# A change to a kernel

A Trainium2 kernel in raw Bass. Each change is traced through the code before it is run; then its result is given, and at the end why.

## The inputs

From the reference program:

~~~python
kernel_name = 'mk_perceiver_d2_seqx_r4_6416e2'
~~~

The reference program's inputs, by name, type and shape:

~~~text
x: float32 [1, 128, 256]
ctx_768: float32 [1, 12544, 192]
L0_xattn_Wq: float32 [256, 256]
L0_xattn_bq: float32 [256]
L0_xattn_Wk: float32 [192, 256]
L0_xattn_bk: float32 [256]
L0_xattn_Wv: float32 [192, 256]
L0_xattn_bv: float32 [256]
L0_xattn_Wo: float32 [256, 256]
L0_xattn_bo: float32 [256]
L0_attn_in_proj_w: float32 [256, 1024]
L0_attn_conv_w: float32 [512, 1, 4]
L0_attn_conv_b: float32 [512]
L0_attn_x_proj_w: float32 [512, 96]
L0_attn_dt_proj_w: float32 [64, 512]
L0_attn_dt_proj_b: float32 [512]
L0_attn_A_log: float32 [512, 16]
L0_attn_D: float32 [512]
L0_attn_out_proj_w: float32 [512, 256]
L0_attn_norm_w: float32 [256]
L0_ffn_Wq: float32 [256, 256]
L0_ffn_bq: float32 [256]
L0_ffn_Wk: float32 [256, 256]
L0_ffn_bk: float32 [256]
L0_ffn_Wv: float32 [256, 256]
L0_ffn_bv: float32 [256]
L0_ffn_Wo: float32 [256, 256]
L0_ffn_bo: float32 [256]
L0_ffn_Wg: float32 [256, 8]
L0_ffn_bg: float32 [8]
L0_ffn_W1: float32 [8, 256, 1024]
L0_ffn_b1: float32 [8, 1024]
L0_ffn_W2: float32 [8, 1024, 256]
L0_ffn_b2: float32 [8, 256]
L1_xattn_q_w: float32 [256, 256]
L1_xattn_q_b: float32 [256]
L1_xattn_kv_w: float32 [192, 512]
L1_xattn_kv_b: float32 [512]
L1_xattn_proj_w: float32 [256, 256]
L1_xattn_proj_b: float32 [256]
L1_attn_Wq: float32 [256, 256]
L1_attn_bq: float32 [256]
L1_attn_lnq_g: float32 [256]
L1_attn_lnq_b: float32 [256]
L1_attn_Wk: float32 [256, 256]
L1_attn_bk: float32 [256]
L1_attn_lnk_g: float32 [256]
L1_attn_lnk_b: float32 [256]
L1_attn_Wv: float32 [256, 256]
L1_attn_bv: float32 [256]
L1_attn_lnv_g: float32 [256]
L1_attn_lnv_b: float32 [256]
L1_attn_Wphi_q: float32 [256, 256]
L1_attn_bphi_q: float32 [256]
L1_attn_Wphi_k: float32 [256, 256]
L1_attn_bphi_k: float32 [256]
L1_attn_lna_g: float32 [256]
L1_attn_lna_b: float32 [256]
L1_attn_W1: float32 [256, 1024]
L1_attn_b1: float32 [1024]
L1_attn_W2: float32 [1024, 256]
L1_attn_b2: float32 [256]
L1_attn_gamma: float32 []
L1_attn_conv_w: float32 [256, 16, 5]
L1_attn_conv_b: float32 [256]
L1_ffn_controller: float32 [256, 16, 4]
L1_ffn_f1: float32 [256, 16, 4, 64]
L1_ffn_f2: float32 [16, 4, 64, 256]
L1_ffn_bias: float32 [16, 4, 64]
~~~

## The kernel

This version passes the check below. Parts that the changes do not touch are left out, as marked.

~~~python
from contextlib import ExitStack
import concourse.bass as bass
from concourse import mybir
ALU = mybir.AluOpType
ACT = mybir.ActivationFunctionType
F32 = mybir.dt.float32
BF16 = mybir.dt.bfloat16
I32 = mybir.dt.int32
AX_X = mybir.AxisListType.X
P = 128
TOK = 128
D = 256
KC = D // P
CTX = 12544
CC = 192
TAIL = CC - P
H = 16
HD = D // H
CK = 896
NCH = CTX // CK
TPC = CK // P
HALF = CK // 2
SLOTS = 6
STACKED = SLOTS * HD
VW = 32
VD = HD + 1
UNITS = 2 * TPC
Q_SPLIT = (0, 1, 2, 0, 1, 0)
K_SPLIT = (0, 0, 0, 1, 1, 2)
CLAMP = 1e4
TAME_LO, TAME_HI = -9800.0, 9900.0
TILES = CTX // P
EARLY = 3
PROJECTION_LOADS = 3
EPS = 1e-5
WARM = (16, 2)
PAIR_OF_ONES = 1.0019378662109375
DI = 512
NB = DI // P
NS = 16
RANK = 64
TAPS = 4
NE = 8
HID = 1024
HB = HID // P
CONV = 5
GR = 16
NG = TOK // GR
ES = 64
EF = 64
PAIRS = ES // 2
KBUFS = 3
VBUFS = 3
A_KST, A_V, A_KTF, A_KP, ARENA, A_GENERAL = 0, 21504, 27216, 29008, 32768, 25088
W_WORDS = 6304
COLS = {}
_n = 0
for _name, _w in (("L0_xattn_bq", KC), ("L0_xattn_bk", KC), ("L1_xattn_q_b", KC), ("L1_xattn_k_b", KC),
                  ("norm_w", KC), ("conv_w", NB * TAPS), ("conv_b", NB), ("dt_b", NB), ("D", NB),
                  ("A_log", NB * NS), ("ffn_bq", KC), ("ffn_bk", KC), ("ffn_b1", NE * HB),
                  ("lconv_b", KC), ("mlp_b1", HB), ("bias", PAIRS)):
    COLS[_name] = (_n, _n + _w)
    _n += _w
NCOLS = _n
ROWS = {}
_n = 0
for _name, _w in (("L0_xattn_bv", D), ("L0_xattn_bo", D), ("L1_xattn_v_b", D), ("L1_xattn_proj_b", D),
                  ("ffn_bv", D), ("ffn_bo", D), ("ffn_bg", NE), ("tie", TOK), ("gamma", 1)):
    ROWS[_name] = (_n, _n + _w)
    _n += _w
NROWS = _n
ROWS1 = {}
_n = 0
for _name, _w in (("bq", D), ("bk", D), ("bv", D), ("lnq_g", D), ("lnk_g", D), ("lnv_g", D),
                  ("lnq_b", D), ("lnk_b", D), ("lnv_b", D), ("bphi_q", D), ("bphi_k", D),
                  ("lna_g", D), ("lna_b", D), ("b2", D)):
    ROWS1[_name] = (_n, _n + _w)
    _n += _w
NROWS1 = _n
STACK = 16 * SLOTS
C_ID, C_BLOCK, C_GROUP, C_HEAD, NCONST = 0, 128, 256, 256 + NG, 256 + NG + 8
def schedule():
    maxima = [step for c in range(NCH) for step in [("b", c, n) for n in range(2 * H)] + [("m", c, 0)]]
    def some(n, c):
        taken = []
        while n and maxima and maxima[0][1] <= c:
            taken.append(maxima.pop(0))
            n -= taken[-1][0] == "b"
        if maxima and maxima[0][0] == "m":
            taken.append(maxima.pop(0))
        return taken
    def score(g):
        return [("s", g // UNITS, g % UNITS), ("e", g // UNITS, g % UNITS)] if g < NCH * UNITS else []
    plan = [("k", 0, 0), ("k", 0, 1), ("k1", 0, 0), ("k", 0, 2), ("k", 0, 3), ("k2", 0, 0), ("k1", 0, 1), ("k2", 0, 1)]
    plan += [("v", 0, n) for n in range(4)] + [("k", 1, n) for n in range(4)] + [("v", 1, n) for n in range(4)]
    plan += [("k1", 1, 0), ("k1", 1, 1), ("k2", 1, 0), ("k2", 1, 1)]
    plan += some(2 * H, 0) + [("row", 0, 0)] + [("k", 2, n) for n in range(2)] + score(0) + [("k", 2, n) for n in range(2, 4)] + score(1)
    values = {0: (0, 1), 2: (2, 3)}
    keys = {5: (0, 1), 7: (2, 3)}
    firsts, seconds = {7: 0, 9: 1}, {10: 0, 11: 1}
    for c in range(NCH):
        per_unit = ((4,) * 8 + (0,) if c == 0 else (1, 3, 1, 3, 3, 1, 3, 1, 3)) + (3, 2, 3, 2, 3)
        for u in range(UNITS):
            if c + 2 < NCH and u in values:
                plan += [("v", c + 2, n) for n in values[u]]
            if c + 3 < NCH and u in keys:
                plan += [("k", c + 3, n) for n in keys[u]]
            plan.append(("pv", c, u))
            if u == UNITS - 1:
                plan.append(("ot", c, 0))
            limit = c + 1 if u < 9 else c + 2
            n = per_unit[u] // 2
            plan += some(n, limit) + score(c * UNITS + u + 2) + some(per_unit[u] - n, limit)
            if u == 4 and c:
                plan.append(("o", c - 1, 0))
            if c == 0 and u < 4:
                plan.append((("k1", 2, 0), ("k1", 2, 1), ("k2", 2, 0), ("k2", 2, 1))[u])
            if c + 3 < NCH and u in firsts:
                plan.append(("k1", c + 3, firsts[u]))
            if c + 3 < NCH and u in seconds:
                plan.append(("k2", c + 3, seconds[u]))
            if c + 1 < NCH and u == 10:
                plan.append(("row", c + 1, 0))
    assert not maxima
    return plan + [("o", NCH - 1, 0)]
def head_of(n):
    return n // 2 % (H // KC) * KC + n // H, n % 2
RING_STEPS = ("row", "v", "o", "b", "k")
RING = 3
SIGNALS = {
    "mamba_pe": ("rmsT_full", "x_dbl_full", "dt_full", "mamba_full"),
    "mamba_act": ("M_std", "M2_std", "A_exp", "res_exp", "xc_exp", "sp_exp", "sp_ln"),
    "mamba_dve": ("M_var", "M_normed", "M2_var", "rms_normed", "rmsT_ready", "A_ready", "conv_ready", "xi_ready",
                  "dr_ready", "bcT_ready", "negabs_ready", "sp_u", "delta_ready", "dtu_ready", "y_ready",
                  "mamba_done"),
    "ffn_pe": ("FxT_full", "Fqk_full", "Fv_full", "Fs_full", "FpT_full", "Fa_full", "FaT_full", "Fo_full",
               "Fx1T_full", "Fg_full", "FgT_full", "Fb2_full"),
    "ffn_act": ("F_std", "FxT_ready", "Fexp_done", "FpT_ready", "Fa_ready", "FaT_ready", "Fx1T_ready",
                "Fgexp_done", "FgT_ready"),
    "ffn_dve": ("F_var", "F_normed", "Fqk_ready", "Fmax_ready", "Fp_ready", "Fx1_ready", "Fgmax_ready",
                "Fg_ready", "ffn_done"),
    "linear_pe": ("GxT_full", "Gqg_full", "GQT_full", "GscT_full", "Gal_full", "GpQT_full", "Gks_full",
                  "GKV_full", "Gnum_full", "GaT_full", "Gconv_full", "Ga2_full", "Ga3T_full", "Gy_full"),
    "linear_act": ("G_std", "GxT_ready", "GQ_std", "GQT_ready", "Gexp_done", "GpQT_ready", "GaT_ready", "GA_std",
                   "Ga3T_ready", "GgT_ready"),
    "linear_dve": ("G_var", "G_normed", "GQ_var", "Gqkv_ready", "Gsc_ready", "GscT_ready", "Gphi_biased",
                   "GalT_ready", "Gphi_ready", "Gpks_ready", "GKV_ready", "Gattn_ready", "GaT2_ready", "GA_var",
                   "GA_normed", "Ga3_ready"),
    "sets_pe": ("SxT_full", "Slog_full", "Sperm_full", "SpT_full", "Sinn_full", "Sy_full"),
    "sets_act": ("S_std", "SxT_ready", "Ssel_ready", "SpT_ready", "Sinter_act"),
    "sets_dve": ("S_var", "S_normed", "perm_ready", "Spd_ready", "Spw_ready", "Sinn_ready", "Sinter_dve"),
}
for _lay in ("L0_", "L1_"):
    SIGNALS[_lay + "pe"] = tuple(_lay + n for n in ("xT_full", "aT_full", "out_full"))
    SIGNALS[_lay + "act"] = tuple(_lay + n for n in ("ln_std", "xT_ready", "aT_ready"))
    SIGNALS[_lay + "dve"] = tuple(_lay + n for n in ("ln_var", "ln_normed", "q_split", "att_ready",
                                                     "attended"))
GROUP_OF = {name: (group, n + 1) for group, names in SIGNALS.items() for n, name in enumerate(names)}
def banks_of(plan):
    out, last = {}, {}
    for step in plan:
        if step[0] in RING_STEPS:
            bank = len(out) % RING
            out[step] = (bank, last.get(bank))
            last[bank] = step
    return out
def build(nc, a, out):
    with ExitStack() as ctx:
        def sb(name, shape, dt=F32):
            return ctx.enter_context(nc.sbuf_tensor(name, shape, dt))
        sems = {}
        def sem(name):
            if name not in sems:
                sems[name] = ctx.enter_context(nc.semaphore(name))
            return sems[name]
        signalled = {}
        def signal(name):
            group, n = GROUP_OF.get(name, (None, 1))
            if group:
                assert signalled.get(group, 0) == n - 1, name
                signalled[group] = n
            return sem(group or name), 1
        def done_of(name):
            group, n = GROUP_OF.get(name, (None, 1))
            return sem(group or name), n
        arena = sb("arena", [P, ARENA])
        warena = sb("warena", [P, W_WORDS])
        cols = sb("cols_sb", [P, NCOLS])
        rows = sb("rows_sb", [P, NROWS])
        consts = sb("consts_sb", [P, NCONST])
        xr = sb("xr", [P, D])
        xn = sb("xn", [P, D])
        xT = sb("xT", [P, KC, TOK])
        wx = sb("wx", [P, 2, 2, D])
        wkv = sb("wkv", [P, 2, 2, D])
        qst = sb("qst", [STACKED + 1, 2, H, TOK], BF16)
        qparts = sb("qparts", [P, 3, KC, TOK], BF16)
        mpart = sb("mpart", [P, 2 * H])
        mneg = sb("mneg", [P, H])
        nmb = sb("nmb", [P, 2, H], BF16)
        nmf = sb("nmf", [P, 2, H])
        mdiff = sb("mdiff", [P, H])
        alpha = sb("alpha", [P, 2, H])
        rowb = sb("rowb", [H, TOK], BF16)
        stats = sb("stats", [P, 3, 6])
        mv = sb("mv", [P, 3, 2])
        var = sb("var", [P, 3])
        std = sb("std", [P, 3])
        rstd = sb("rstd", [P, 3])
        tmp = [sb(f"tmp{i}", [P, D]) for i in range(2)]
        small = sb("small", [P, 64])
        unused = sb("unused", [1, 32])
        wild = sb("wild", [1, 1], I32)
        def af(lo, n):
            return arena[:, lo:lo + n]
        kst = arena[:, A_KST:A_V].bitcast(BF16).rearrange("p (b h k) -> p b h k", b=KBUFS, h=H)
        vv = af(A_V, VBUFS * TPC * H * VD).rearrange("p (b t h d) -> p b t h d", b=VBUFS, t=TPC, h=H)
        ctxt = warena[:, 0:2 * 2 * CK].rearrange("p (b c k) -> p b c k", b=2, c=2)
        ktf = af(A_KTF, 2 * CK)
        kparts = af(A_KP, 3 * CK).bitcast(BF16).rearrange("p (s k) -> p s k", s=3)
        work = sb("work", [P, 3976])
        oacc = work[:, 2048:2048 + H * VW].rearrange("p (h d) -> p h d", h=H)
        ots = work[:, 2560:2560 + 4 * TOK]
        pbuf = work[:, 0:2 * 8 * TOK].rearrange("p (b k) -> p b k", b=2)
        ones = work[0:KBUFS * H, 0:HALF]
        st = ctx.enter_context(nc.psum_tensor("st", [P, 4, 512], F32))
        ot = ctx.enter_context(nc.psum_tensor("ot", [P, 512], F32))
        ring = ctx.enter_context(nc.psum_tensor("ring", [P, RING, 512], F32))
        pb = [st[:, i] for i in range(4)] + [ot[:, :]] + [ring[:, i] for i in range(RING)]
        ident = consts[:, C_ID:C_ID + P]
        blockmask = consts[:, C_BLOCK:C_BLOCK + P]
        groupmask = consts[:, C_GROUP:C_GROUP + NG]
        headmask = consts[:, C_HEAD:C_HEAD + 8]
        def col(name):
            return cols[:, COLS[name][0]:COLS[name][1]]
        def row(name):
            return rows[:, ROWS[name][0]:ROWS[name][1]]
        def row1(name):
            return rows1[:, ROWS1[name][0]:ROWS1[name][1]]
        scratch_bc = nc.dram_tensor("scratch_bc", [2 * NS, TOK], F32).ap()
        def carve(base, shapes):
            views, at = {}, 0
            for name, dims in shapes:
                n = 1
                for d in dims:
                    n *= d
                v = base[:, at:at + n]
                if len(dims) == 2:
                    v = v.rearrange("p (a b) -> p a b", a=dims[0])
                if len(dims) == 3:
                    v = v.rearrange("p (a b c) -> p a b c", a=dims[0], b=dims[1])
                views[name] = v
                at += n
            assert at <= base.shape[1], (at, base.shape)
            return views
        w0 = carve(warena[:, :], (("in_proj", (KC, 2 * DI)), ("x_proj", (NB, RANK + 2 * NS)), ("dt_proj", (DI,)),
                                  ("out_proj", (NB, D)), ("Wq", (KC, D)), ("Wk", (KC, D)), ("Wv", (KC, D)),
                                  ("Wo", (KC, D)), ("Wg", (KC, NE)), ("b2", (D,))))
        w1 = carve(warena[:, :], (("Wq", (KC, D)), ("Wk", (KC, D)), ("Wv", (KC, D)), ("Wphi_q", (KC, D)),
                                  ("Wphi_k", (KC, D)), ("W1", (KC, HID)),
                                  ("conv_w", (KC, CONV, HD)), ("controller", (KC, ES))))
        m_hc = af(EARLY * 4096, 2 * NS * TOK).rearrange("p (b k) -> p b k", b=2)
        m_ = carve(arena[:, 4 * 4096:], (("dA", (2, NS * TOK)), ("dBu", (2, NS * TOK)), ("h", (NS * TOK,)),
                                         ("bc", (2 * NS * TOK,)), ("dr", (TOK,)), ("bcT", (TOK,)),
                                         ("A", (NB * NS,))))
        m2 = carve(arena[:, 4 * 4096 + 14656:], (("xpad", (NB, TOK + TAPS - 1)), ("xi", (NB, TOK)),
                                                       ("sres", (NB, TOK))))
        m3 = carve(work[:, :], tuple((n, (NB, TOK)) for n in ("z", "e", "u", "l", "dtu")))
        ew = [carve(af(4096 * e, 4096), (("W1", (KC, HID)), ("W2", (HB, D)))) for e in range(NE)]
        f_ = carve(work[:, :], (("q", (KC, TOK)), ("k", (KC, TOK)), ("v", (D,)), ("p", (TOK,)),
                                                 ("pT", (TOK,)), ("aT", (KC, TOK)), ("x1", (D,)),
                                                 ("hT", (HB, TOK)), ("hT1", (HB, TOK)), ("g", (NE,)), ("gT", (TOK,)), ("y", (D,))))
        hT2 = [f_["hT"], f_["hT1"]]
        f1 = af(0, KC * ES * EF).rearrange("p (k n) -> p k n", k=KC)
        f2 = af(8192, PAIRS * D).rearrange("p (k n) -> p k n", k=PAIRS)
        wide = af(16384, 2 * PAIRS * 4 * NG)
        spread = wide[:, 0:PAIRS * 4 * NG].rearrange("p (q r) -> p q r", q=PAIRS)
        inner = wide[:, PAIRS * 4 * NG:].rearrange("p (q r) -> p q r", q=PAIRS)
        inter = af(18432, PAIRS // 4 * D).rearrange("p (s d) -> p s d", d=D)
        spreadT = af(24576, PAIRS // 4 * TOK).rearrange("p (s t) -> p s t", t=TOK)
        mlp_w2 = af(16384, HB * D).rearrange("p (k n) -> p k n", k=HB)
        rows1 = af(20480, NROWS1)
        l_ = carve(arena[:, 24576:], (("qkv", (3, D)), ("QT", (2, KC, TOK)), ("phi", (2, D)), ("prod", (D,)),
                                      ("scT", (TOK + 1,)), ("pks", (D,)), ("pk0", (D,)), ("KV", (KC, P)),
                                      ("pQT", (KC, TOK)), ("attn", (D,)), ("aT", (KC, TOK + CONV - 1)),
                                      ("aT2", (KC, TOK)), ("a3", (D,)), ("gT", (HB, TOK)),
                                      ("cw", (KC * CONV, P)), ("mean", (P,)), ("ones", (P,)), ("permT", (TOK,)), ("perm", (ES,)),
                                      ("gmax", (NG,)), ("alpha", (H,)), ("ksum", (D,)), ("den", (H,))))
        g_ = carve(arena[:, 0:A_GENERAL], (("qm", (H, TOK)), ("mb", (H * TOK,)), ("s", (H * TOK,)), ("nan", (H * TOK,)),
                                       ("kT", (KC, P)), ("v", (H, VW)), ("ctx", (2, P)), ("acc", (4 * TOK,)),
                                       ("vsum", (D + 1,)), ("avg", (P,)), ("one", (P,)), ("m", (H,)),
                                       ("oT", (H, VW)), ("use", (D,)), ("keep", (D,)), ("mean", (D,))))
        pdiag = af(20480, ES * NG).rearrange("p (e g) -> p e g", g=NG)
        selT = af(20480 + 512, KC * 512).rearrange("p (k n) -> p k n", k=KC)
        block = ctx.enter_context(nc.Block())
        FREE = {"row": ("row_out", 1), "v": ("v_out", 4), "o": ("o_added", 1), "b": ("b_max", 2 * H), "k": ("k_out", 4)}
        TAILS = (slice(0, TAIL), slice(TAIL, P))
        AHEAD = {"row": 0, "v": 0, "o": 1, "b": 0, "k": 0}
        PLAN = schedule()
        BANKS = banks_of(PLAN)
        @block.sync
        def _(sp):
            def load(dst, src, name):
                sp.dma_start(dst, src).then_inc(sem(name), 16)
            def chunked(w):
                return w.rearrange("(k p) n -> p k n", p=P)
            load(xr[:, :], a["x"], "x_in")
            load(consts[:, :], a["consts"], "const_in")
            load(cols[:, :], a["cols"], "const_in")
            def attention_weights(lay):
                load(wx[:, 0], chunked(a[f"{lay}_wq"]), f"{lay}_wq_in")
                load(wkv[:, 0], a[f"{lay}_wkv"][:, 0:P].rearrange("n p d -> p n d"), f"{lay}_wkv_in")
                for part in range(2):
                    load(wkv[part * TAIL:(part + 1) * TAIL, 1], a[f"{lay}_wkv"][:, P:CC].rearrange("n p d -> p n d"),
                         f"{lay}_wkv_in")
                load(wx[:, 1], chunked(a[f"{lay}_wo"]), f"{lay}_wo_in")
            def load_ctx(lay, par, at):
                load(ctxt[:, par, 0], a["ctxT"][0:P, at:at + CK], f"{lay}_ctx_in{par}")
                for part in range(2):
                    load(ctxt[part * TAIL:(part + 1) * TAIL, par, 1], a["ctxT"][P:CC, at:at + CK],
                         f"{lay}_ctx_in{par}")
            def stack(lay, c):
                b = c % KBUFS
                if c >= KBUFS:
                    sp.wait_ge(sem(f"{lay}_s_full"), (c - KBUFS + 1) * UNITS)
                for m in range(KC):
                    for part in range(3):
                        sp.wait_ge(sem(f"{lay}_k{part + 1}_done"), KC * c + m + 1)
                        for s in range(SLOTS):
                            if K_SPLIT[s] == part:
                                load(kst[s:SLOTS * HD:SLOTS, b].rearrange("l (h m) k -> l h m k", m=KC)[:, :, m],
                                     kparts[:, part, m * CK:(m + 1) * CK], f"{lay}_kst{m}_in")
            def attention_loads(lay, later_weights):
# ... lines 334 to 336 left out
                for s, part in enumerate(Q_SPLIT):
                    load(qst[s:SLOTS * HD:SLOTS, 0].rearrange("l (h m) t -> l h (m t)", m=KC),
                         qparts[:, part].rearrange("p m t -> p (m t)"), f"{lay}_qst_in")
                for c in range(NCH):
                    stack(lay, c)
                    if c + 2 < NCH:
                        sp.wait_ge(sem(f"{lay}_v_full"), 4 * (c + 1))
                        load_ctx(lay, c % 2, (c + 2) * CK)
                sp.wait_ge(sem(f"{lay}_v_full"), 4 * NCH)
                later_weights()
            load_ctx("L0", 0, 0)
            attention_weights("L0")
            load_ctx("L0", 1, CK)
            def weights0():
                load(rows[:, :], a["rows"].partition_broadcast(P), "rows_in")
                for name in ("in_proj", "out_proj", "Wq", "Wk", "Wv", "Wo", "Wg"):
                    load(w0[name], chunked(a["w0_" + name]), "w0_in")
                load(w0["x_proj"], chunked(a["w0_x_proj"]), "w0_in")
                load(w0["dt_proj"][0:RANK], a["w0_dt_proj"], "w0_in")
                load(w0["b2"][0:NE], a["w0_b2"], "w0_in")
# ... lines 357 to 380 left out
            def weights1():
                for name in ("Wq", "Wk", "Wv", "Wphi_q", "Wphi_k", "W1", "controller"):
                    load(w1[name], chunked(a["w1_" + name]), "w1_in")
                load(w1["conv_w"], a["w1_conv_w"].rearrange("(k p) c o -> p k c o", p=P), "w1_in")
# ... lines 385 to 394 left out
        def _(pool):
            def attention(lay):
                def rest(c, m):
                    pool.wait_ge(sem(f"{lay}_k1_done"), KC * c + m + 1)
                    nc.gpsimd.tensor_tensor(ktf[:, m * CK:(m + 1) * CK], ktf[:, m * CK:(m + 1) * CK],
                                            kparts[:, 0, m * CK:(m + 1) * CK], ALU.subtract
                                            ).then_inc(*signal(f"{lay}_r_done"))
                    pool.wait_ge(sem(f"{lay}_r_done"), KC * c + m + 1)
                def third(c, m):
                    pool.wait_ge(sem(f"{lay}_k2_done"), KC * c + m + 1)
                    nc.gpsimd.tensor_tensor(kparts[:, 2, m * CK:(m + 1) * CK], ktf[:, m * CK:(m + 1) * CK],
                                            kparts[:, 1, m * CK:(m + 1) * CK], ALU.subtract
                                            ).then_inc(*signal(f"{lay}_k3_done"))
                    pool.wait_ge(sem(f"{lay}_k3_done"), KC * c + m + 1)
                def split(c):
                    for m in range(KC):
                        rest(c, m)
                    for m in range(KC):
                        third(c, m)
# ... lines 414 to 419 left out
                pool.wait_ge(*done_of(f"{lay}_qst_copied"))
                for c in range(2, NCH):
                    split(c)
            attention("L0")
# ... lines 424 to 426 left out
        def _(pe):
            def mm(o, l, r, start=True, stop=True, **kw):
                return nc.tensor.matmul(o, l, r, start=start, stop=stop, **kw)
            def transpose2(src, bank, ready, done):
                pe.wait_ge(*done_of(ready))
                for k in range(KC):
                    last = nc.tensor.transpose(pb[bank][:, k * P:(k + 1) * P], src[:, k * P:(k + 1) * P], ident)
                last.then_inc(*signal(done))
            def keep_clock(n, bank=4):
                for _ in range(n):
                    mm(pb[bank][:, 0:P], ident, ident)
            def project(bank, lhs, rhs, done, n=KC):
                for k in range(n):
                    last = mm(bank, lhs(k), rhs(k), start=(k == 0), stop=(k == n - 1))
                if done:
                    last.then_inc(*signal(done))
                return last
# ... lines 444 to 479 left out
            def attention(lay):
# ... lines 481 to 489 left out
                for step in PLAN:
# ... lines 491 to 521 left out
                    if kind == "b":
# ... lines 523 to 527 left out
                        mm(ring[:, bank, 0:HALF], qst[0:STACKED, 0, h], kst[0:STACKED, c % KBUFS, h, hf * HALF:(hf + 1) * HALF]
                           ).then_inc(*signal(f"{lay}_b_full"))
                    if kind == "row":
                        pe.wait_ge(sem(f"{lay}_m_done"), c + 1)
                        nc.tensor.transpose(ring[0:H, bank, 0:TOK], nmf[:, c % 2], ident).then_inc(*signal(f"{lay}_row_full"))
                    if kind == "s":
                        if n == 0:
                            pe.wait_ge(sem(f"{lay}_row_in"), 16 * (c + 1))
                            if c == 0:
                                pe.wait_ge(sem(f"{lay}_ones_set"), 2)
                                pe.wait_ge(sem(f"{lay}_ones_in"), 16)
                                pe.wait_ge(*done_of(f"{lay}_qst_copied"))
                        pe.wait_ge(sem(f"{lay}_exp_done"), c * UNITS + n + 1)
                        t, hf = n // 2, n % 2
                        for hh in range(8):
# ... lines 543 to 545 left out
                        last.then_inc(*signal(f"{lay}_s_full"))
                    if kind == "pv":
                        t, hf = n // 2, n % 2
                        if n == 0:
                            pe.wait_ge(sem(f"{lay}_v_out"), 4 * (c + 1))
                            pe.wait_ge(sem(f"{lay}_ot_out"), c + 1)
                        pe.wait_ge(sem(f"{lay}_exp_done"), c * UNITS + n + 3)
                        for hh in range(8):
                            h = 8 * hf + hh
                            g, j = h // 4, h % 4
                            last = mm(ot[32 * j:32 * j + VD, g * TOK:(g + 1) * TOK], vv[:, c % VBUFS, t, h],
                                      pbuf[:, n % 2, hh * TOK:(hh + 1) * TOK], start=(t == 0 and g == 0),
                                      stop=(t == TPC - 1 and g == 3), skip_group_check=True,
                                      tile_position=(0, 32 * j))
                        last.then_inc(*signal(f"{lay}_pv_done"))
# ... lines 561 to 571 left out
            def mamba():
# ... lines 573 to 576 left out
                for n in range(2 * NB):
                    project(pb[n // 4][:, (n % 4) * P:(n % 4 + 1) * P],
                            lambda k: w0["in_proj"][:, k, n * P:(n + 1) * P], lambda k: xT[:, k],
                            "in_proj_full" if n in (NB - 1, 2 * NB - 1) else None)
                keep_clock(30, 6)
                pe.wait_ge(*done_of("xi_ready"))
# ... lines 583 to 600 left out
            def ffn():
# ... lines 602 to 604 left out
                for n, w in enumerate(("Wq", "Wk")):
                    for m in range(KC):
                        project(pb[n][:, m * P:(m + 1) * P], lambda k: w0[w][:, k, m * P:(m + 1) * P],
                                lambda k: xT[:, k], None if (n, m) != (1, 1) else "Fqk_full")
                project(pb[2][:, 0:D], lambda k: xT[:, k], lambda k: w0["Wv"][:, k], "Fv_full")
                pe.wait_ge(*done_of("Fqk_ready"))
# ... lines 611 to 623 left out
                def hidden(e):
                    pe.wait_ge(sem(f"expert_in{e}"), 32)
                    if e >= 2:
                        pe.wait_ge(sem("Fh_dve"), e - 1)
                        pe.wait_ge(sem("Fh_act"), e - 1)
                    for n in range(HB):
                        project(pb[2 * (e % 2) + n // 4][:, (n % 4) * P:(n % 4 + 1) * P],
                                lambda k: ew[e]["W1"][:, k, n * P:(n + 1) * P], lambda k: xT[:, k],
                                "Fh_full" if n % 4 == 3 else None)
                def down(e):
                    pe.wait_ge(sem("Fh_dve"), e + 1)
                    pe.wait_ge(sem("Fh_act"), e + 1)
                    if e >= 2:
                        pe.wait_ge(sem("Fy_added"), e - 1)
                    project(pb[5 + e % 2][:, 0:D], lambda k: hT2[e % 2][:, k], lambda k: ew[e]["W2"][:, k],
                            "Fy_full", HB)
# ... lines 640 to 649 left out
            def linear_attention():
# ... lines 651 to 707 left out
                for n in range(HB):
                    project(pb[n // 4][:, (n % 4) * P:(n % 4 + 1) * P], lambda k: w1["W1"][:, k, n * P:(n + 1) * P],
                            lambda k: xT[:, k], "Gh_full" if n % 4 == 3 else None)
                keep_clock(4)
                pe.wait_ge(*done_of("GgT_ready"))
# ... lines 713 to 771 left out
        def _(act):
            def root(tag, n=1):
                act.wait_ge(*done_of(f"{tag}_var"))
                nc.scalar.activation(std[:, 0:n], var[:, 0:n], ACT.Sqrt).then_inc(*signal(f"{tag}_std"))
            preloads = list(range(unused.shape[1]))
            def preload(func):
                n = preloads.pop(0)
                nc.scalar.activation(unused[:, n:n + 1], ident[0:1, 0:1], func)
            def copy_T(dst, bank, full, ready, n=D):
                act.wait_ge(*done_of(full))
                nc.scalar.copy(dst.rearrange("p k t -> p (k t)"), pb[bank][:, 0:n]).then_inc(*signal(ready))
# ... lines 783 to 795 left out
            def attention(lay, bk):
# ... lines 797 to 799 left out
                for step in PLAN:
# ... lines 801 to 803 left out
                    if kind == "k":
                        m, hf = n // 2, n % 2
                        if n == 0 and c:
                            act.wait_ge(sem(f"{lay}_k3_done"), KC * c)
                        act.wait_ge(sem(f"{lay}_k_full"), 4 * c + n + 1)
                        nc.scalar.activation(ktf[:, m * CK + hf * HALF:m * CK + (hf + 1) * HALF],
                                             ring[:, BANKS[step][0], 0:HALF], ACT.Identity, bias=bk[:, m:m + 1]
                                             ).then_inc(*signal(f"{lay}_k_out"))
                    if kind == "k1":
                        act.wait_ge(sem(f"{lay}_k_out"), 4 * c + 2 * n + 2)
                        if c:
                            act.wait_ge(sem(f"{lay}_kst{n}_in"), STACK * c)
                        nc.scalar.copy(kparts[:, 0, n * CK:(n + 1) * CK], ktf[:, n * CK:(n + 1) * CK]
                                       ).then_inc(*signal(f"{lay}_k1_done"))
                    if kind == "k2":
                        act.wait_ge(sem(f"{lay}_r_done"), KC * c + n + 1)
                        nc.scalar.copy(kparts[:, 1, n * CK:(n + 1) * CK], ktf[:, n * CK:(n + 1) * CK]
                                       ).then_inc(*signal(f"{lay}_k2_done"))
                    if kind == "v":
                        tiles = min(2, TPC - 2 * n)
                        if n == 0 and c >= VBUFS:
                            act.wait_ge(sem(f"{lay}_pv_done"), (c - VBUFS + 1) * UNITS + 2)
                        act.wait_ge(sem(f"{lay}_v_full"), 4 * c + n + 1)
                        nc.scalar.copy(vv[:, c % VBUFS, 2 * n:2 * n + tiles, :, 0:HD],
                                       ring[:, BANKS[step][0], 0:tiles * D].rearrange("p (t h d) -> p t h d", t=tiles, h=H)
                                       ).then_inc(*signal(f"{lay}_v_out"))
                    if kind == "row":
                        act.wait_ge(sem(f"{lay}_row_full"), c + 1)
                        if c:
# ... lines 833 to 837 left out
                    if kind == "e":
                        act.wait_ge(sem(f"{lay}_s_full"), c * UNITS + n + 1)
                        act.wait_ge(sem(f"{lay}_pv_done"), c * UNITS + n + 1)
                        nc.scalar.activation(pbuf[:, n % 2],
                                             st[:, 2 * (n % 2):2 * (n % 2) + 2].rearrange("p b k -> p (b k)"),
                                             ACT.Exp).then_inc(*signal(f"{lay}_exp_done"))
                    if kind == "ot":
                        act.wait_ge(sem(f"{lay}_pv_done"), (c + 1) * UNITS + 2)
                        if c:
                            act.wait_ge(sem(f"{lay}_o_full"), c)
# ... lines 848 to 961 left out
        def _(dve):
            steps = [0]
            def link(ins):
                steps[0] += 1
                ins.then_inc(*signal("dve_step"))
                dve.wait_ge(sem("dve_step"), steps[0])
            V = nc.vector
            def norm(tag, src, dst):
                link(V.bn_stats(stats[:, 0], src))
                link(V.bn_aggr(mv[:, 0], stats[:, 0]))
                V.tensor_scalar(var[:, 0:1], mv[:, 0, 1:2], EPS, None, ALU.add).then_inc(*signal(f"{tag}_var"))
                dve.wait_ge(*done_of(f"{tag}_std"))
                link(V.reciprocal(rstd[:, 0:1], std[:, 0:1]))
                V.tensor_scalar(dst, src, mv[:, 0, 0:1], rstd[:, 0:1], ALU.subtract, ALU.mult).then_inc(*signal(f"{tag}_normed"))
                dve.wait_ge(*done_of(f"{tag}_normed"))
            def general_path():
                tame, nm = small[:, 16:32], nmf[:, (NCH - 1) % 2]
                link(V.tensor_scalar(tame, nm, -TAME_HI, None, ALU.is_gt))
                link(V.scalar_tensor_tensor(out=tame, in0=nm, scalar=-TAME_LO, in1=tame, op0=ALU.is_lt, op1=ALU.mult))
# ... lines 981 to 992 left out
                    def follow(ins):
                        count[0] += 1
                        ins.then_inc(sem("g_step"), 1)
                        dve.wait_ge(sem("g_step"), count[0])
# ... lines 997 to 1045 left out
            def attention(lay, bq, bv, bo):
# ... lines 1047 to 1071 left out
                for step in PLAN:
                    kind, c, n = step
                    if kind == "b":
                        dve.wait_ge(sem(f"{lay}_b_full"), 2 * H * c + n + 1)
                        if n == 0 and c:
                            dve.wait_ge(sem(f"{lay}_mneg"), c)
                        h, hf = head_of(n)
# ... lines 1079 to 1092 left out
                    if kind == "o":
# ... lines 1094 to 1100 left out
                        V.tensor_tensor(oacc[:, :, :], ring[:, BANKS[step][0]].rearrange("p (h d) -> p h d", h=H),
                                        oacc[:, :, :], ALU.add).then_inc(*signal(f"{lay}_o_added"))
                dve.wait_ge(sem(f"{lay}_o_added"), NCH + 1)
                link(V.reciprocal(small[:, 0:H], oacc[:, :, HD]))
                t3 = tmp[0].rearrange("p (h d) -> p h d", h=H)
# ... lines 1106 to 1116 left out
            def sigmoid_of_exp(t):
                link(V.tensor_scalar(t, t, 1.0, None, ALU.add))
                link(V.reciprocal(t, t))
            def mamba():
# ... lines 1121 to 1139 left out
                for t in range(TAPS):
                    for b in range(NB):
                        w = col("conv_w")[:, b * TAPS + t:b * TAPS + t + 1]
                        if t == 0:
                            ins = V.tensor_scalar(m3["z"][:, b], m2["xpad"][:, b, 0:TOK], w,
                                                  col("conv_b")[:, b:b + 1], ALU.mult, ALU.add)
                        else:
                            ins = V.scalar_tensor_tensor(out=m3["z"][:, b], in0=m2["xpad"][:, b, t:t + TOK],
                                                         scalar=w, in1=m3["z"][:, b], op0=ALU.mult, op1=ALU.add)
# ... lines 1149 to 1185 left out
                def inputs(b):
                    V.tensor_tensor(m_["dBu"][:, b % 2].rearrange("p (n t) -> p n t", n=NS),
                                    m3["dtu"][:, b:b + 1].broadcast_to([P, NS, TOK]),
                                    m_["bc"][:, 0:NS * TOK].rearrange("p (n t) -> p n t", n=NS), ALU.mult
                                    ).then_inc(sem("dBu_ready"), 1)
                def gated(b):
                    dve.wait_ge(sem("summed"), b + 1)
                    link(V.scalar_tensor_tensor(out=m3["u"][:, b], in0=m2["xi"][:, b], scalar=col("D")[:, b:b + 1],
                                                in1=pb[2 + 2 * (b % 2)][:, 0:TOK], op0=ALU.mult, op1=ALU.add))
                    link(V.tensor_tensor(m3["u"][:, b], m3["u"][:, b], m2["sres"][:, b], ALU.mult))
# ... lines 1196 to 1218 left out
            def ffn():
# ... lines 1220 to 1225 left out
                dve.wait_ge(*done_of("Fv_full"))
                V.tensor_tensor(f_["v"], pb[2][:, 0:D], row("ffn_bv"), ALU.add)
                dve.wait_ge(*done_of("Fs_full"))
                link(V.reduce_max(small[:, 4:5], pb[3][:, 0:TOK], AX_X))
# ... lines 1230 to 1232 left out
                V.tensor_scalar(f_["p"], f_["p"], small[:, 5:6], None, ALU.mult).then_inc(*signal("Fp_ready"))
                link(V.tensor_tensor(f_["x1"], xn[:, :], row("ffn_bo"), ALU.add))
                dve.wait_ge(*done_of("Fo_full"))
                V.tensor_tensor(f_["x1"], pb[0][:, 0:D], f_["x1"], ALU.add).then_inc(*signal("Fx1_ready"))
                dve.wait_ge(*done_of("Fx1_ready"))
                dve.wait_ge(*done_of("Fg_full"))
                link(V.tensor_tensor(small[:, 8:16], pb[4][:, 0:NE], row("ffn_bg"), ALU.add))
                V.tensor_reduce(small[:, 2:3], small[:, 8:16], AX_X, ALU.max, negate=True).then_inc(*signal("Fgmax_ready"))
                link(V.tensor_tensor(xr[:, :], xr[:, :], f_["x1"], ALU.add))
# ... lines 1242 to 1245 left out
                def hidden(e):
                    dve.wait_ge(sem("Fh_full"), 2 * e + 1)
                    if e >= 2:
                        dve.wait_ge(sem("Fy_full"), e - 1)
                    for n in range(4):
                        ins = V.tensor_scalar(hT2[e % 2][:, n], pb[2 * (e % 2)][:, n * P:(n + 1) * P],
                                              col("ffn_b1")[:, e * HB + n:e * HB + n + 1], 0.0, ALU.add, ALU.max)
                    ins.then_inc(*signal("Fh_dve"))
                def add(e):
                    dve.wait_ge(sem("Fy_full"), e + 1)
                    V.scalar_tensor_tensor(out=xr[:, :], in0=pb[5 + e % 2][:, 0:D], scalar=f_["g"][:, e:e + 1],
                                           in1=xr[:, :], op0=ALU.mult, op1=ALU.add).then_inc(*signal("Fy_added"))
                    dve.wait_ge(sem("Fy_added"), e + 1)
# ... lines 1259 to 1267 left out
            def linear_attention():
# ... lines 1269 to 1347 left out
                for k in range(KC):
                    ins = V.tensor_scalar(l_["aT2"][:, k], pb[7][:, k * P:(k + 1) * P], col("lconv_b")[:, k:k + 1],
                                          row("gamma"), ALU.add, ALU.mult)
                link(ins)
                V.tensor_tensor(l_["aT2"], l_["aT2"], l_["aT"][:, :, 2:2 + TOK], ALU.add).then_inc(*signal("GaT2_ready"))
# ... lines 1353 to 1363 left out
            def sets():
# ... lines 1365 to 1368 left out
                g3 = lambda t: t.rearrange("p (g t) -> p g t", t=GR)
                link(V.tensor_tensor(lg, pb[6][0:ES, 0:TOK], row("tie")[0:ES], ALU.add))
                link(V.reduce_max(l_["gmax"][0:ES], g3(lg), AX_X))
                V.tensor_tensor(g3(l_["permT"][0:ES]), g3(lg),
# ... lines 1373 to 1400 left out
            dve.wait_ge(sem("const_in"), 32)
            attention("L0", col("L0_xattn_bq"), row("L0_xattn_bv"), row("L0_xattn_bo"))
            mamba()
            ffn()
            attention("L1", col("L1_xattn_q_b"), row("L1_xattn_v_b"), row("L1_xattn_proj_b"))
            linear_attention()
            sets()
            V.memset(small[:, 63:64], 0.0).then_inc(*signal("result_ready"))
_ARRAYS = []
def _lay_out(t):
    import numpy as np
    f = {k: np.asarray(v) for k, v in t.items()}
    def per_partition(v):
        return v.reshape(-1, P).T
    def head_last(v):
        return np.moveaxis(v.reshape(v.shape[:-1] + (H // KC, KC, HD)), -3, -1).reshape(v.shape)
# ... lines 1417 to 1436 left out
    rows = {
# ... lines 1438 to 1440 left out
        "tie": np.tile(tie, NG), "gamma": f["L1_attn_gamma"].reshape(1),
# ... lines 1442 to 1473 left out
def kernel(**inputs):
    import concourse.bacc as _bacc
    from concourse.bass_utils import run_bass_kernel_spmd as _run
    nc = _bacc.Bacc("TRN2", target_bir_lowering=False, num_devices=1)
    arrays = _lay_out(inputs)
    aps = {k: nc.dram_tensor(k, v.shape, mybir.dt.from_np(v.dtype), kind="ExternalInput").ap()
           for k, v in arrays.items()}
    out = nc.dram_tensor("result", (TOK, D), F32, kind="ExternalOutput").ap()
    build(nc, aps, out)
    r = _run(nc, [arrays], core_ids=[0])
    return r.results[0]["result"].reshape(1, TOK, D)
~~~

## The check

Each version is built for the chip and then run in the instruction-level simulator with its race detector on. The run must end, and the outputs must be finite and agree with the reference within bounds. A version can fail by a data race, a semaphore race, a deadlock, NaN or inf, wrong values, a read of memory that it has not written, or a refusal by the build. The simulator fills memory that was never written with NaN and refuses most reads of bytes that still belong to an earlier tile.

## Change 1, to the kernel above

~~~diff
--- before.py
+++ after.py
@@ -96,31 +96,32 @@
     plan += [("k1", 1, 0), ("k1", 1, 1), ("k2", 1, 0), ("k2", 1, 1)]
     plan += some(2 * H, 0) + [("row", 0, 0)] + [("k", 2, n) for n in range(2)] + score(0) + [("k", 2, n) for n in range(2, 4)] + score(1)
     values = {0: (0, 1), 2: (2, 3)}
-    keys = {5: (0, 1), 7: (2, 3)}
-    firsts, seconds = {7: 0, 9: 1}, {10: 0, 11: 1}
+    keys = {3: (0, 1), 5: (2, 3)}
     for c in range(NCH):
-        per_unit = ((4,) * 8 + (0,) if c == 0 else (1, 3, 1, 3, 3, 1, 3, 1, 3)) + (3, 2, 3, 2, 3)
-        for u in range(UNITS):
-            if c + 2 < NCH and u in values:
-                plan += [("v", c + 2, n) for n in values[u]]
-            if c + 3 < NCH and u in keys:
-                plan += [("k", c + 3, n) for n in keys[u]]
-            plan.append(("pv", c, u))
-            if u == UNITS - 1:
+        per_pair = ((8, 8, 8, 8, 0) if c == 0 else (4, 4, 4, 4, 3)) + (7, 6)
+        for w in range(UNITS // 2):
+            if w == 5 and c + 1 < NCH:
+                plan.append(("row", c + 1, 0))
+            plan += [("pv", c, 2 * w), ("pv", c, 2 * w + 1)]
+            if w == UNITS // 2 - 1:
                 plan.append(("ot", c, 0))
-            limit = c + 1 if u < 9 else c + 2
-            n = per_unit[u] // 2
-            plan += some(n, limit) + score(c * UNITS + u + 2) + some(per_unit[u] - n, limit)
-            if u == 4 and c:
+            limit = c + 1 if w < 5 else c + 2
+            n = per_pair[w]
+            plan += some(n // 4, limit) + score(c * UNITS + 2 * w + 2) + some(n // 4, limit)
+            plan += score(c * UNITS + 2 * w + 3) + some(n // 4, limit)
+            if w in values and c + 2 < NCH:
+                plan += [("v", c + 2, k) for k in values[w]]
+            if w in keys and c + 3 < NCH:
+                plan += [("k", c + 3, k) for k in keys[w]]
+            plan += some(n - 3 * (n // 4), limit)
+            if w == 1 and c:
                 plan.append(("o", c - 1, 0))
-            if c == 0 and u < 4:
-                plan.append((("k1", 2, 0), ("k1", 2, 1), ("k2", 2, 0), ("k2", 2, 1))[u])
-            if c + 3 < NCH and u in firsts:
-                plan.append(("k1", c + 3, firsts[u]))
-            if c + 3 < NCH and u in seconds:
-                plan.append(("k2", c + 3, seconds[u]))
-            if c + 1 < NCH and u == 10:
-                plan.append(("row", c + 1, 0))
+            if c == 0 and w < 4:
+                plan.append((("k1", 2, 0), ("k1", 2, 1), ("k2", 2, 0), ("k2", 2, 1))[w])
+            if c and w == 0 and c + 2 < NCH:
+                plan.append(("k2", c + 2, 1))
+            if c + 3 < NCH and w >= 4:
+                plan.append((("k1", c + 3, 0), ("k2", c + 3, 0), ("k1", c + 3, 1))[w - 4])
     assert not maxima
     return plan + [("o", NCH - 1, 0)]
 def head_of(n):
~~~

### Trace

1. The hunks, all inside `schedule()`:
   - `keys` moves from `{5, 7}` (unit index) to `{3, 5}` (pair index). `firsts` and `seconds` go.
   - The unit loop becomes a loop over 7 pairs `w`, with `per_pair` in place of `per_unit`. This touches the order of "b"/"m" steps, hence ring banks, `b_full` and `m_done`.
   - `row(c+1)` moves from after unit 10 to the head of pair 5 (`row_full`, `row_in`, `nmf`).
   - Two "pv" steps now stand together before two `score` calls (`ot`, `pbuf`, `st`, `pv_done`, `exp_done`).
   - "v" and "k" steps move behind the scores (ring banks, `ctxt`, `ktf`, `vv`).
   - "o" goes to w=1. "k1"/"k2" of chunk 2 go to w=0..3 of c=0. "k1"/"k2" of chunk c+3 go to w=4..6, with `k2(c+2,1)` at w=0 of the next chunk (`kparts`, `k1_done`, `k2_done`, `r_done`, `k3_done`).

   No shape, buffer or semaphore changes; only the step order that PE, ACT and DVE each walk.

2. Does `assert not maxima` still hold? Chunk 0's 32 "b" steps are taken before the loop by `some(2 * H, 0)`.
   - At c=0, w=0..3 take 8 each as 2+2+2+2, which is 32 with limit chunk 1. The "m" of chunk 1 is popped by the last call of w=3. Pair 4 takes 0. Pairs 5 and 6 take 7 (1+1+1+4) and 6 (1+1+1+3), which is 13 of chunk 2.
   - At c=1, w=0..4 take 4+4+4+4+3 = 19, and 13+19 = 32. "m" follows at w=4.
   - At c=12, the 19 finish chunk 13. At c=13 the list is empty.

   The list drains, so the schedule is built.

3. Is `row(c+1)` after its "m"? "m" of chunk c+1 is taken at w=3 (c=0) or w=4 (c>=1), and the row stands at the head of w=5. PE waits `pe.wait_ge(sem(f"{lay}_m_done"), c + 1)` for an earlier step. The ACT lines 833 to 837 of the row are left out, so nothing is claimed about them.

4. Can the paired pv/score order block itself? The wait constants imply two initial increments on both `exp_done` and `pv_done`. In chunk 0, `pv(0)` waits `exp_done` >= 3, which is e(0); `pv(1)` waits 4, which is e(1). Both scores are emitted before the loop.
   - Then s(2) waits 3 and s(3) waits 4, both already met. e(2) waits `pv_done` >= 3 and `s_full` >= 3.
   - A middle pair, w=3: pv(6), pv(7), s(8) and e(8) with `pv_done` >= 9, which is 2 initial plus pv(0..6). That is earlier in the plan.
   - The last pair, w=6, scores units 14 and 15, which belong to chunk c+1. For the last chunk `score` returns an empty list.

   `pbuf[:, n % 2]` is rewritten by e(n) only after pv(n-2), by that same `pv_done` wait. This part is ordered.

5. "v" steps: v(c+2, 0..1) come at w=0 and 2..3 at w=2. At c=1 these write slot 0 of `vv`, and `v(3,0)` waits `pv_done` >= (3-3+1)*14+2 = 16, i.e. all of chunk 0's pv, emitted earlier. No cycle arises there.

6. The "k" chain next. In the steady state, c=1:
   - w=0 appends `k2(3,1)`.
   - w=3 appends k(4,0), k(4,1).
   - w=4 appends k1(4,0).
   - w=5 appends k(4,2), k(4,3) and then k2(4,0).
   - w=6 appends k1(4,1).
   - c=2, w=0 appends k2(4,1).

   ACT's `k(4,0)` waits `act.wait_ge(sem(f"{lay}_k3_done"), KC * c)`, i.e. 8, which is the whole split of chunk 3. That needs k2(3,1), emitted at w=0 of the same chunk, earlier. GpSimd's `rest(c,1)` precedes `third(c,0)`, but k2(4,0) needs only `r_done` >= 9, given by `rest(4,0)` after k1(4,0). The steady state closes.

7. The first trip differs: chunk 2's k1/k2 are placed by `if c == 0 and w < 4`, one per pair. w=0 gives k1(2,0), w=1 k1(2,1), w=2 k2(2,0), w=3 k2(2,1). At c=0, w=3 the `w in keys` lines also fire, since `keys = {3: (0, 1), ...}` and 0+3 < 14: they append k(3,0) and k(3,1). Which comes first? The `keys` lines stand above the remaining `some(...)` and above the `c == 0 and w < 4` append. The tail of pair 3 is therefore k(3,0), k(3,1), two "b" and the "m", then k2(2,1). In the kernel above, k2(2,1) came at u=3 and k(3,0) at u=5.

8. Does ACT's k(3,0) depend on k2(2,1)? In `if kind == "k":`, with c=3 and n=0, ACT executes `act.wait_ge(sem(f"{lay}_k3_done"), KC * c)`, i.e. `k3_done` >= 6. One increment comes per `third(c, m)`. `stack` counts `KC * c + m + 1` for it too, so 6 is reached only by `third(2,1)`, which `split(2)` issues from `for c in range(2, NCH)`.
   - `third(2,1)` first does `pool.wait_ge(sem(f"{lay}_k2_done"), KC * c + m + 1)`, i.e. `k2_done` >= 6.
   - `k2_done` is incremented by ACT's "k2" step. Before k(3,0) the plan holds k2(0,0), k2(0,1), k2(1,0), k2(1,1), k2(2,0): five.
   - The sixth is k2(2,1), behind k(3,0) on ACT, whose body walks `for step in PLAN:` in order. The Trainium skill's ScalarE queue is strict FIFO, and a blocked wait holds what follows.

9. Could the sixth increment come from elsewhere? Lines 414 to 419, the GpSimd side before `split(2)`, are left out. Yet `k2_done` and `k3_done` are used as exact per-chunk counts by `stack`, by the "k2" step's sibling waits and by `third`. An early extra count would let `stack` copy unwritten parts, so the printed counts give five. ACT lines 801 to 803 are left out too; the printed branches take their kind, c and n from the step in plan order.

10. The cycle: ACT at k(3,0) waits for GpSimd's `third(2,1)`, which waits for ACT's k2(2,1), queued later. PE then stalls: s(8) and s(9) of pair 3 are issued and their e steps precede k(3,0) on ACT, so pv(8), pv(9) of w=4 can run. But s(10)'s exponential e(10) is behind k(3,0), so pv(10) waits for ever. DVE and SP stop behind them. No data value matters, so every schedule meets it, in layer L0's first chunk.

11. Remaining places:
    - `kparts` reuse: k1 waits `kst{n}_in` >= 96*c, and k2 and third follow it through `r_done`, so no overwrite appears.
    - `ctxt` for chunk 3 is loaded after `v_full` >= 8, and v(1) is in the prelude.
    - "o" at w=1 for chunk c-1 follows "ot" of c-1.
    - `banks_of` recomputes ring banks from the new plan and keeps each wait on an earlier step.

    None of these fails before step 10.

12. Weighing: the only fault found is the ACT to GpSimd to ACT cycle at c=0, w=3. It is certain, because it rests on printed in-order waits. Nothing earlier in the plan was found to race. The forecast is a hang in which ACT stands at `k3_done` >= 6 with the count at 5.

Verdict before the run: it deadlocks (chance of passing: 3 in 100).

### Result

The version deadlocked.

~~~text
DeadlockException: Deadlock detected!
simulate(): machine quiescent with 46 timeline(s) still parked — deadlock:
  core 0 I-12264: parked on SemWait { wait: SyncWait { sync_type: semaphore, id: 114, ant_name: Some("L0_k3_done"), wait_mode: sem_ge_imm, wait_value: Some(6), wait_reg: None }, receive_overhead_ns: 4 }
  core 0 I-133: parked on SemWait { wait: SyncWait { sync_type: semaphore, id: 113, ant_name: Some("L0_k2_done"), wait_mode: sem_ge_imm, wait_value: Some(6), wait_reg: None }, receive_overhead_ns: 0 }
  core 0 I-14766: parked on SemWait { wait: SyncWait { sync_type: semaphore, id: 168, ant_name: Some("L0_b_full"), wait_mode: sem_ge_imm, wait_value: Some(64), wait_reg: None }, receive_overhead_ns: 7 }
  core 0 I-1561: parked on SemWait { wait: SyncWait { sync_type: semaphore, id: 166, ant_name: Some("L0_k_out"), wait_mode: sem_ge_imm, wait_value: Some(13), wait_reg: None }, receive_overhead_ns: 29 }
[cut]
~~~

## Trying a fix

Steps 7 to 10: `L0_k3_done` at 6 is ACT's wait in k(3,0), and `L0_k2_done` at 6 is the count for which `third(2,1)` waits, as SP's `stack` for chunk 2 does. The message is cut. k2(2,1) must precede k(3,0); moving the chunk 2 append above the `keys` lines does that. Later chunks already have it.

~~~diff
--- before.py
+++ after.py
@@ -112,4 +112,6 @@
             if w in values and c + 2 < NCH:
                 plan += [("v", c + 2, k) for k in values[w]]
+            if c == 0 and w < 4:
+                plan.append((("k1", 2, 0), ("k1", 2, 1), ("k2", 2, 0), ("k2", 2, 1))[w])
             if w in keys and c + 3 < NCH:
                 plan += [("k", c + 3, k) for k in keys[w]]
@@ -117,6 +119,4 @@
             if w == 1 and c:
                 plan.append(("o", c - 1, 0))
-            if c == 0 and w < 4:
-                plan.append((("k1", 2, 0), ("k1", 2, 1), ("k2", 2, 0), ("k2", 2, 1))[w])
             if c and w == 0 and c + 2 < NCH:
                 plan.append(("k2", c + 2, 1))
~~~

Pair 3 of chunk 0 now ends k2(2,1), k(3,0), k(3,1), so the sixth `k2_done` lets `third(2,1)` bring `k3_done` to 6. "k1" and "k2" take no ring bank, so banks and the "b" counts stay. For c >= 1, k2(c+2,1) at w=0 precedes k(c+3,0) at w=3. The remaining risk is a left-out wait in the row, "o" or "m" branches that assumed the old order; none is visible. Chance of passing: 85 in 100.

The patched version passed the check.

The run confirms that the cycle is gone and that no second fault shows in either layer; the patched version was not run on a chip. The patch cures the fault and gives up no part of the change: of the steps that ACT's printed branches take, only pair 3's change their order. Still, k(3,0) waits for `third(2,1)` right behind k2(2,1). The forecast's "now ends k2(2,1), k(3,0), k(3,1)" is false: two "b" steps and the "m" follow.

## Why change 1 failed

ACT, PE and DVE each walk PLAN in order, so a step that waits for another engine's count must stand after the steps of its own engine that are needed to bring that count to the awaited value. The rule is in the code. The old loop had the same wait, protected by k2(2,1) at u=3 and k(3,0) at u=5. A chip would hang too, by the Trainium skill's page on debugging hangs, which lists unsatisfiable semaphore waits (not run).

The trace in hindsight. Steps 7 and 8 decided it, and both hold.

Step 10 has one false passage: "so pv(8), pv(9) of w=4 can run". PE likely stands earlier; its ring wait is in left-out lines. After k(3,0) and k(3,1), pair 3's tail has two "b" steps, n = 30 and 31. With `RING = 3`, n = 31 takes k(3,0)'s bank, which fits the wait for `k_out` >= 13, and DVE is left at `b_full` >= 64. "pv(10) waits for ever" therefore names a step that PE does not reach.

Steps 3 and 9 touch left-out lines and say so; step 8's counts for chunks 0 and 1 rest on such lines too, which step 9 argues. The result settles step 9's doubt: `k2_done` had not reached 6. The trace named no second fault, and the patched version showed none.

To carry over. When a change reorders a plan that several in-order engines walk, check separately the trips whose steps are specially placed, here the first: each step that waits on another engine's count must come after the steps of its own engine that are needed to bring that count to the awaited value.
